# A change to a kernel

A Trainium2 kernel in raw Bass. Each change is traced through the code before it is run; then its result is given, and at the end why.

## The inputs

From the reference program:

~~~python
kernel_name = 'mk_flamingo_gated_d2_seqx_r8_9a86ac'
~~~

The reference program's inputs, by name, type and shape:

~~~text
x: float32 [4, 256, 256]
ctx_512: float32 [4, 256, 64]
g_xattn: float32 [2]
g_ffn: float32 [2]
L0_xattn_W0: float32 [8, 64, 32]
L0_xattn_a_self0: float32 [8, 32]
L0_xattn_a_neigh0: float32 [8, 32]
L0_xattn_b0: float32 [8, 32]
L0_xattn_W1: float32 [8, 256, 32]
L0_xattn_a_self1: float32 [8, 32]
L0_xattn_a_neigh1: float32 [8, 32]
L0_xattn_b1: float32 [8, 32]
L0_ffn_gate_w: float32 [704, 256]
L0_ffn_up_w: float32 [704, 256]
L0_ffn_down_w: float32 [256, 704]
L0_ffn_gate_s: float32 [704]
L0_ffn_up_s: float32 [704]
L0_ffn_down_s: float32 [256]
L1_xattn_Wq: float32 [64, 64]
L1_xattn_Wk: float32 [64, 64]
L1_xattn_gamma_raw: float32 []
L1_ffn_gate_w: float32 [8, 256]
L1_ffn_w1: float32 [8, 512, 256]
L1_ffn_w2: float32 [8, 256, 512]
L1_ffn_w3: float32 [8, 512, 256]
~~~

## The kernel

This version passes the check below. Parts that the changes do not touch are left out, as marked.

~~~python
from contextlib import ExitStack
import concourse.bass as bass
from concourse import mybir
F32, I32, U32, BF16 = mybir.dt.float32, mybir.dt.int32, mybir.dt.uint32, mybir.dt.bfloat16
ALU = mybir.AluOpType
ACT = mybir.ActivationFunctionType
AX = mybir.AxisListType
P = 128
B, N, C = 4, 256, 256
T = B * N // P
D = 64
H, FO = 8, 32
WX = H * FO + 2 * H
INTER = 704
IT = -(-INTER // P)
E, F = 8, 512
TOPK = max(1, int(N * 0.3))
ROUNDS = -(-TOPK // 8)
GUESS, AIM, SLOPE = 0.524, TOPK - 8, 100.0
HUGE = 2.0 ** 100
SLOTS = 2 * B * N
NB = SLOTS // P + E - 1
NL = NB + 2
PAIRS_MIN, PAIRS_MAX = SLOTS // P // 2, (NB - 1) // 2
PAD = 4096
HT = T // 2
HN = HT * P
EPS = 1e-5
BIG = 1e10
LEAD, ULPS, LOGIT = 2e4, 2.0 ** -21, 2000.0
def rows(ap):
    n = 1
    for s in ap.shape:
        n *= s
    flat = ap if len(ap.shape) == 1 else ap.rearrange("a b -> (a b)")
    return flat.rearrange("(a n) -> a n", a=1).to_broadcast([P, n])
def build(nc, x_in, ctx_in, ctxT_in, g_xattn, g_ffn, gamma, w0_in, w0T_in, b0_in, w1_in, w1T_in, a_in, b1_in,
          gw_in, uw_in, dw_in, gs_in, us_in, ds_in, wq_in, wk_in, rg_in, e1_in, e3_in, e2_in,
          out, force_general=False):
    xn3_dram = nc.dram_tensor("xn3_rows", [B * N, C], F32, kind="Internal").ap()
    ctx = ExitStack()
    with ctx:
        def sb(name, shape, dt=F32):
            return ctx.enter_context(nc.sbuf_tensor(name, shape, dt))
        def sem(name):
            return ctx.enter_context(nc.semaphore(name))
        PS = ctx.enter_context(nc.psum_tensor("PS", [P, 8, 512], F32))
        ident = sb("ident", [P, P])
        ones = sb("ones", [P, P])
        before = sb("before", [P, P])
        iota_p = sb("iota_p", [P, P])
        iota_e = sb("iota_e", [P, E])
        iota_q = sb("iota_q", [P, E])
        iota_b = sb("iota_b", [P, NL])
        token = sb("token", [P, 2, 2 * T])
        nhalf = sb("nhalf", [P, HT])
        x = sb("x", [P, T, C])
        ctx_s = sb("ctx_s", [P, T, D])
        ctxT = sb("ctxT", [D, B * N])
        w0x = sb("w0x", [D, WX])
        w1x = sb("w1x", [P, 2, WX])
        b0 = sb("b0", [P, 2])
        b1 = sb("b1", [P, C])
        gates = sb("gates", [P, 5])
        tg = sb("tg", [P, 5])
        cc = sb("cc", [P, 4])
        e1 = sb("e1", [P, E * 1024])
        e3 = sb("e3", [P, E * 1024])
        e2 = sb("e2", [P, E * 1024])
        gw = e1[:, 5 * 1024:5 * 1024 + 2 * INTER].rearrange("p (k n) -> p k n", k=2)
        uw = e3[:, 5 * 1024:5 * 1024 + 2 * INTER].rearrange("p (k n) -> p k n", k=2)
        dw = e2[:, 5 * 1024:5 * 1024 + IT * C].rearrange("p (k n) -> p k n", k=IT)
        gs = sb("gs", [P, IT])
        us = sb("us", [P, IT])
        hgs = sb("hgs", [P, IT])
        cgu = sb("cgu", [P, IT])
        dsr = sb("dsr", [P, C])
        wq = sb("wq", [D, D])
        wk = sb("wk", [D, D])
        rg = sb("rg", [P, 2, E])
        xr = x
        at = (7 * 1024, 3 * 1024)
        mask = [e1[:, a:a + 1024].rearrange("p (t c) -> p t c", t=HT) for a in (7 * 1024, 4 * 1024)]
        hot = [e3[:, a:a + 1024].rearrange("p (t c) -> p t c", t=HT) for a in at]
        hotT = [e2[:, a:a + 1024].rearrange("p (b m c) -> p b m c", b=2, m=2) for a in at]
        g0T = [sb("g0T", [D, HN]), e3[0:D, 4 * 1024:4 * 1024 + HN]]
        h0T = [sb("h0T", [P, 2, HN]), e2[:, 4 * 1024:5 * 1024].rearrange("p (k n) -> p k n", k=2)]
        feat = [sb("feat", [P, HT, WX]),
                e1[:, 2 * 1024:2 * 1024 + HT * WX].rearrange("p (t c) -> p t c", t=HT)]
        st0 = sb("st0", [P, T, 2 * H])
        zb = sb("zb", [P, HT * C])
        zc = sb("zc", [P, HT * C])
        xn = sb("xn", [P, HT, C])
        xnT = sb("xnT", [P, 2, 2, HN])
        th = sb("th", [P, 2, F])
        wbuf = sb("wbuf", [P, 2, F])
        hT = sb("hT", [P, IT, HN])
        w0T = wbuf[:, 0, 0:2 * D].rearrange("p (k n) -> p k n", k=2)
        avec = wbuf[:, 0, 2 * D:2 * D + 4 * 2 * H].rearrange("p (l k n) -> p l k n", l=2, k=2)
        w1T = wbuf[:, 1, :].rearrange("p (k n) -> p k n", k=2)
        z = [zb, zc]
        sim = sb("sim", [P, T, N])
        work = sb("work", [P, 2, N])
        a2 = sb("a2", [P, T, N])
        row_stat = sb("row_stat", [P, T, 6])
        row_mv = sb("row_mv", [P, T, 2])
        row_dev = sb("row_dev", [P, T])
        half_power = sb("half_power", [P, T])
        guess = sb("guess", [P, T])
        bar = sb("bar", [P, 4, T])
        signs = sb("signs", [P, T])
        step = sb("step", [P, T])
        above = sb("above", [P, T])
        top16 = sb("top16", [P, T, 16])
        found = sb("found", [P, 2, T])
        iota_16 = sb("iota_16", [P, 16])
        top8 = sb("top8", [P, 8])
        rs = sb("rs", [P, 3, HT])
        stat = sb("stat", [P, HT, 6])
        mv = sb("mv", [P, HT, 2])
        veps = sb("veps", [P, HT])
        rstd = sb("rstd", [P, HT])
        top = sb("top", [P, HT, 8])
        lead = sb("lead", [P, 2, HT])
        good = sb("good", [P, 2, HT + 2 * HT * 2 * H])
        gsm = sb("gsm", [P, 2 * HT * 2 * H])
        gmin = sb("gmin", [P, 2, 2])
        flag = sb("flag", [P, 3], I32)
        gctxT = sb("gctxT", [D, N])
        gfeat = feat[0][:, 0:2, :]
        gD = sb("gD", [P, 2, P])
        gEa = h0T[0][:, 0, :].rearrange("p (a n) -> p a n", a=2)
        gEb = h0T[0][:, 1, :].rearrange("p (a n) -> p a n", a=2)
        gnm = sb("gnm", [P, 2])
        gsum = sb("gsum", [P, 2])
        grs = sb("grs", [P, 2])
        gout = feat[0][:, 2:4, 0:C]
        sc = sb("sc", [P, T, E])
        mx8 = sb("mx8", [P, T, 8])
        ix8 = sb("ix8", [P, T, 8], U32)
        idxf = sb("idxf", [P, T, 2])
        O = sb("O", [P, 2, T, E])
        Os = sb("Os", [P, E, T])
        Dk = sb("Dk", [P, 2, T, E])
        Fk = sb("Fk", [P, 2, T, E])
        second = sb("second", [P, T, E])
        Ek = sb("Ek", [P, 2, T, E])
        ab = sb("ab", [P, T, E])
        mk = sb("mk", [P, 2 * T])
        nb = sb("nb", [P, E, E])
        nblk = sb("nblk", [P, E])
        incl = sb("incl", [P, E])
        base = sb("base", [P, E])
        one8 = sb("one8", [P, E])
        ecmp = sb("ecmp", [P, NL, E])
        which = ecmp[:, 0:T * 16 // E, :].rearrange("p a b -> p (a b)").rearrange("p (t n) -> p t n", t=T)
        eblk = sb("eblk", [P, NL])
        eoff = sb("eoff", [P, NL], I32)
        blocks = sb("blocks", [P, 2], I32)
        run = sb("run", [P, E, T])
        same_e = sb("same_e", [P, E, T])
        slf = sb("slf", [P, 2 * T])
        sli = sb("sli", [P, 2 * T], I32)
        sji = sb("sji", [P, 2 * T], I32)
        spi = sb("spi", [P, 2 * T], I32)
        sjf = sb("sjf", [P, 2 * T])
        spf = sb("spf", [P, 2 * T])
        RH = sb("RH", [P, 6, 2 * T, NL], BF16)
        places = sb("places", [P, 2 * T, P], BF16)
        parts = sb("parts", [P, 3, 2 * T], BF16)
        rest = sb("rest", [P, 2 * T])
        lst = sb("lst", [P, NL])
        tokens = sb("tokens", [P, NL])
        idsu = sb("idsu", [P, NL], U32)
        coef = sb("coef", [P, NL])
        gidx = [sb(f"gidx{q}", [P, 1], U32) for q in range(2)]
        sidx = [sb(f"sidx{q}", [P, 1], U32) for q in range(2)]
        xg = [zc[:, q * C:(q + 1) * C] for q in range(2)]
        hh = [hT[:, q, :] for q in range(2)]
        hhT = [hT[:, 2 + q, :] for q in range(2)]
        yv = [hT[:, 4, q * C:(q + 1) * C] for q in range(2)]
        xgT = [hT[:, 5, q * C:(q + 1) * C].rearrange("p (k n) -> p k n", k=2) for q in range(2)]
        x_loaded = [sem(f"x_loaded{h}") for h in range(2)]
        ctx_loaded = sem("ctx_loaded")
        qk_loaded = sem("qk_loaded")
        gates_loaded = sem("gates_loaded")
        logits_loaded = sem("logits_loaded")
        gat_loaded = sem("gat_loaded")
        ffn_loaded = sem("ffn_loaded")
        router_loaded = sem("router_loaded")
        experts_loaded = sem("experts_loaded")
        consts = sem("consts")
        gates_tanh = sem("gates_tanh")
        dve_done = sem("dve_done")
        act_done = sem("act_done")
        pool_done = sem("pool_done")
        pool_passed = sem("pool_passed")
        var_ready = sem("var_ready")
        rstd_ready = sem("rstd_ready")
        qk_done = sem("qk_done")
        qk_copied = sem("qk_copied")
        sim_done = sem("sim_done")
        sim_copied = sem("sim_copied")
        sig_ready = sem("sig_ready")
        row_var_ready = sem("row_var_ready")
        row_dev_ready = sem("row_dev_ready")
        guess_ready = sem("guess_ready")
        row_counted = sem("row_counted")
        found_ready = sem("found_ready")
        lost_counted = sem("lost_counted")
        lost_ready = sem("lost_ready")
        full_search = sem("full_search")
        a2_ready = sem("a2_ready")
        a2T_done = sem("a2T_done")
        x3_ready = sem("x3_ready")
        wa_done = sem("wa_done")
        wa_copied = sem("wa_copied")
        scales_ready = sem("scales_ready")
        st0_done = sem("st0_done")
        st0_copied = sem("st0_copied")
        hot_ready = sem("hot_ready")
        hotT_done = sem("hotT_done")
        hotT_copied = sem("hotT_copied")
        g0_done = sem("g0_done")
        g0_copied = sem("g0_copied")
        h0_done = sem("h0_done")
        h0_exp = sem("h0_exp")
        h0_ready = sem("h0_ready")
        feat_done = sem("feat_done")
        feat_copied = sem("feat_copied")
        out1_done = sem("out1_done")
        out1_read = sem("out1_read")
        out1_exp = sem("out1_exp")
        good_ready = sem("good_ready")
        graph_over = sem("graph_over")
        bad_counted = sem("bad_counted")
        flag_ready = sem("flag_ready")
        general = [sem(f"general{h}") for h in range(2)]
        xn_ready = sem("xn_ready")
        xnT_done = sem("xnT_done")
        xnT_copied = sem("xnT_copied")
        ffn_g_done = sem("ffn_g_done")
        ffn_u_done = sem("ffn_u_done")
        ffn_tanh = sem("ffn_tanh")
        ffn_h_ready = sem("ffn_h_ready")
        down_done = sem("down_done")
        down_read = sem("down_read")
        rows_stored = sem("rows_stored")
        out_stored = sem("out_stored")
        scores_done = sem("scores_done")
        scores_read = sem("scores_read")
        d_ready = sem("d_ready")
        ek_ready = sem("ek_ready")
        onehots_ready = sem("onehots_ready")
        count_done = sem("count_done")
        rank_done = sem("rank_done")
        rh_ready = sem("rh_ready")
        ph_ready = sem("ph_ready")
        eoff_ready = sem("eoff_ready")
        blocks_ready = sem("blocks_ready")
        list_done = sem("list_done")
        list_ready = sem("list_ready")
        coef_ready = sem("coef_ready")
        gidx_set = sem("gidx_set")
        gathered = [sem(f"gathered{q}") for q in range(2)]
        xgT_done = sem("xgT_done")
        xgT_copied = sem("xgT_copied")
        up1_done = sem("up1_done")
        up3_done = sem("up3_done")
        silu_tanh = sem("silu_tanh")
        w_ready = sem("w_ready")
        gated = sem("gated")
        hhT_done = sem("hhT_done")
        hhT_copied = sem("hhT_copied")
        y_done = sem("y_done")
        y_scaled = sem("y_scaled")
        sidx_set = sem("sidx_set")
        scattered = [sem(f"scattered{q}") for q in range(2)]
        CONSTS = 15
        BANK = (6, 4)
        WARM_UP = 12
        PARTS = ((0, HT), (HT, HT // 2), (HT + HT // 2, HT // 2))
        TURN_BANK = (6, 0, 2)
        SCHEDULE = ([("queries", 0), ("pick", 0), ("graph_hot", 0), ("pick", 1), ("graph_first", 0),
                     ("graph_hidden", 0), ("hidden_elu", 0), ("sims", 0), ("graph_hot", 1), ("spread", 0),
                     ("logits", 0),
                     ("scales", 0), ("graph_first", 1), ("count", 0), ("graph_feat", 0), ("move", 1),
                     ("graph_hidden", 1), ("hidden_elu", 1), ("count", 1), ("graph_out", 0),
                     ("graph_feat", 1), ("graph_elu", 0), ("move", 2), ("graph_out", 1),
                     ("graph_check", 0), ("norm_ffn", 0), ("turn_ffn", 0), ("graph_elu", 1), ("sigmoids", 0)]
                    + [("ffn_up", 0, 0), ("graph_check", 1), ("norm_ffn", 1), ("ffn_up", 0, 1), ("ffn_up", 0, 2),
                       ("turn_ffn", 1), ("ffn_up", 0, 3), ("lost", 0), ("ffn_up", 0, 4), ("ffn_up", 0, 5),
                       ("keep", 0), ("keep", 1)]
                    + [("ffn_down", 0), ("attn_stats", 0), ("ffn_up", 1, 0), ("kept", 0), ("attn", 0),
                       ("moe_stats", 0), ("ffn_up", 1, 1), ("norm_moe", 0), ("ffn_up", 1, 2), ("turn_moe", 0),
                       ("ffn_up", 1, 3), ("router", 0), ("ffn_up", 1, 4), ("choices", 0), ("ffn_up", 1, 5)]
                    + [("ffn_down", 1), ("attn_stats", 1), ("kept", 1), ("ffn_down", 2), ("attn_stats", 2), ("attn", 1),
                       ("moe_stats", 1), ("attn", 2), ("moe_stats", 2), ("norm_moe", 1), ("turn_moe", 1),
                       ("norm_moe", 2), ("turn_moe", 2), ("router", 1), ("router", 2), ("choices", 1),
                       ("choices", 2)])
        order = lambda names: {stage: n for n, stage in enumerate(s for s in SCHEDULE if s[0] in names)}
        LN = order(("pick", "norm_ffn", "attn_stats", "moe_stats"))
        XT = order(("turn_ffn", "turn_moe"))
        HEAD_STEPS = 12
        PRE_STEPS, MID_STEPS, POST_STEPS = 3, 7, 5
        BATCH_STEPS = PRE_STEPS + MID_STEPS + POST_STEPS + 2 * H * HEAD_STEPS
        def pairs_in_use(engine):
            engine.wait_ge(blocks_ready, 1)
            return engine.value_load(blocks[0:1, 1:2], min_val=PAIRS_MIN, max_val=PAIRS_MAX)
        block = ctx.enter_context(nc.Block())
        @block.sync
        def _(sp):
            xv = x_in.rearrange("(t p) c -> p t c", p=P)
            sp.dma_start(x[:, 0:HT, :], xv[:, 0:HT, :]).then_inc(x_loaded[0], 16)
            sp.dma_start(ctxT[:, :], ctxT_in).then_inc(qk_loaded, 16)
            sp.dma_start(ctx_s[:, :, :], ctx_in.rearrange("(t p) d -> p t d", p=P)).then_inc(ctx_loaded, 16)
            sp.dma_start(w0x[:, 0:H * FO], w0_in).then_inc(gat_loaded, 16)
            sp.dma_start(w1x[:, :, 0:H * FO], w1_in.rearrange("(k p) n -> p k n", p=P)).then_inc(gat_loaded, 16)
            sp.dma_start(b0[:, :], b0_in).then_inc(gat_loaded, 16)
            sp.dma_start(b1[:, :], rows(b1_in)).then_inc(gat_loaded, 16)
            sp.dma_start(x[:, HT:T, :], xv[:, HT:T, :]).then_inc(x_loaded[1], 16)
            full = INTER // P
            for w, src in ((gw, gw_in), (uw, uw_in)):
                sp.dma_start(w[:, :, :], src.rearrange("(k p) n -> p k n", p=P)).then_inc(ffn_loaded, 16)
            for v, src in ((gs, gs_in), (us, us_in)):
                sp.dma_start(v[:, :], src).then_inc(ffn_loaded, 16)
            sp.dma_start(dw[:, 0:full, :], dw_in[0:full * P, :].rearrange("(k p) n -> p k n", p=P))\
              .then_inc(ffn_loaded, 16)
            sp.dma_start(dw[0:INTER - full * P, full, :], dw_in[full * P:INTER, :]).then_inc(ffn_loaded, 16)
            sp.dma_start(dsr[:, :], rows(ds_in)).then_inc(ffn_loaded, 16)
            sp.dma_start(rg[:, :, :], rg_in.rearrange("(k p) n -> p k n", p=P)).then_inc(router_loaded, 16)
            def load_expert(e):
                for w, src in ((e1, e1_in), (e3, e3_in), (e2, e2_in)):
                    sp.dma_start(w[:, e * 1024:(e + 1) * 1024], src[e]).then_inc(experts_loaded, 16)
            for e in range(2):
                load_expert(e)
            sp.wait_ge(graph_over, 2)
            for e in (2, 3, 4, 7):
                load_expert(e)
            for p, (t, n) in enumerate(PARTS):
                if p == 1:
                    sp.wait_ge(down_done, len(PARTS))
                    load_expert(5)
                    load_expert(6)
                sp.wait_ge(x3_ready, p + 1)
                sp.dma_start(out.rearrange("(t p) c -> p t c", p=P)[:, t:t + n, :],
                             xr[:, t:t + n, :]).then_inc(out_stored, 16)
                sp.wait_ge(xn_ready, XT["turn_moe", p] + 1)
                sp.dma_start(xn3_dram.rearrange("(t p) c -> p t c", p=P)[:, t:t + n, :],
                             xn[:, t % HT:t % HT + n, :]).then_inc(rows_stored, 16)
            sp.wait_ge(out_stored, 16 * len(PARTS))
            sp.wait_ge(rows_stored, 16 * len(PARTS))
        @block.gpsimd
        def _(pool):
            done = [0]
            def own(ins):
                done[0] += 1
                ins.then_inc(pool_done, 1)
                pool.wait_ge(pool_done, done[0])
            pool.memset(ones[:, :], 1.0).then_inc(consts, 1)
            pool.memset(nhalf[:, :], -0.5).then_inc(consts, 1)
            pool.memset(one8[:, :], 1.0).then_inc(consts, 1)
            own(pool.memset(ident[:, :], 0.0))
            pool.affine_select(out=ident[:, :], in_=ident[:, :], compare_op=ALU.not_equal, fill=1.0,
                               base=0, pattern=[[-1, P]], channel_multiplier=1).then_inc(consts, 1)
            own(pool.memset(before[:, :], 1.0))
            pool.affine_select(out=before[:, :], in_=before[:, :], compare_op=ALU.is_gt, fill=0.0,
                               base=0, pattern=[[1, P]], channel_multiplier=-1).then_inc(consts, 1)
            small = dict(allow_small_or_imprecise_dtypes=True)
            pool.iota(iota_p[:, :], [[1, P]], base=0, channel_multiplier=0, **small).then_inc(consts, 1)
            pool.iota(iota_e[:, :], [[1, E]], base=0, channel_multiplier=0, **small).then_inc(consts, 1)
            pool.iota(iota_q[:, :], [[P, E]], base=0, channel_multiplier=0, **small).then_inc(consts, 1)
            pool.iota(iota_b[:, :], [[1, NL]], base=0, channel_multiplier=0, **small).then_inc(consts, 1)
            own(pool.memset(same_e[:, :, :], 1.0))
            pool.memset(same_e[:, :, 0], 0.0).then_inc(consts, 1)
            pool.iota(token[:, 0, :], [[0, 2], [1, T]], base=1, channel_multiplier=0, **small).then_inc(consts, 1)
            pool.iota(token[:, 1, :], [[0, 2 * T]], base=0, channel_multiplier=1, **small).then_inc(consts, 1)
            pool.memset(zc[:, 0:2 * C], 0.0).then_inc(consts, 1)
            pool.memset(half_power[:, :], 0.5).then_inc(consts, 1)
            pool.iota(iota_16[:, :], [[1, 16]], base=0, channel_multiplier=0, **small).then_inc(consts, 1)
            pool.wait_ge(consts, CONSTS)
            for (name, i), n in LN.items():
                if (name, i) == ("norm_ffn", 0):
                    pool.wait_ge(row_var_ready, 1)
                    pool.tensor_tensor(row_dev[:, :], row_mv[:, :, 1], half_power[:, :], ALU.pow)\
                        .then_inc(row_dev_ready, 1)
                first, tiles = (PARTS[i][0] % HT, PARTS[i][1]) if name in ("attn_stats", "moe_stats") else (0, HT)
                pool.wait_ge(var_ready, n + 1)
                pool.tensor_tensor(rstd[:, first:first + tiles], veps[:, first:first + tiles],
                                   nhalf[:, 0:tiles], ALU.pow).then_inc(rstd_ready, 1)
            def gather(j, q):
                pool.tensor_copy(gidx[q][:, :], idsu[:, bass.ds(j, 1)]).then_inc(gidx_set, 1)
                pool.wait_ge(gidx_set, j + 1)
                pool.sem_inc(pool_passed)
                pool.indirect_dma_start(
                    out=xg[q], out_offset=None, in_=xn3_dram,
                    in_offset=bass.IndirectOffsetOnAxis(ap=gidx[q][:, 0:1], axis=0),
                    bounds_check=bound, oob_is_err=False).then_inc(gathered[q], 16)
            def scatter(j, q):
                pool.tensor_copy(sidx[q][:, :], idsu[:, bass.ds(j, 1)]).then_inc(sidx_set, 1)
                pool.wait_ge(sidx_set, j + 1)
                pool.wait_ge(y_scaled, j + 1)
                pool.sem_inc(pool_passed)
                pool.indirect_dma_start(
                    out=out, out_offset=bass.IndirectOffsetOnAxis(ap=sidx[q][:, 0:1], axis=0),
                    in_=yv[q], in_offset=None,
                    bounds_check=bound, oob_is_err=False, compute_op=ALU.add).then_inc(scattered[q], 16)
            bound = pool.to_reg(B * N - 1)
            pool.wait_ge(list_ready, 1)
            pool.wait_ge(rows_stored, 16 * len(PARTS))
            pool.wait_ge(out_stored, 16 * len(PARTS))
            gather(0, 0)
            gather(1, 1)
            pool.wait_ge(xgT_done, 1)
            pool.wait_ge(gathered[0], 16)
            gather(2, 0)
            def pair(i, first=False):
                j = i * 2 + 1
                pool.wait_ge(xgT_done, j + 1)
                pool.wait_ge(gathered[1], i * 16 + 16)
                gather(j + 2, 1)
                if not first:
                    pool.wait_ge(scattered[1], i * 16)
                scatter(j - 1, 0)
                pool.wait_ge(xgT_done, j + 2)
                pool.wait_ge(gathered[0], i * 16 + 32)
                gather(j + 3, 0)
                pool.wait_ge(scattered[0], i * 16 + 16)
                scatter(j, 1)
            pair(0, first=True)
            pairs = pairs_in_use(pool)
            with pool.Fori(1, pairs) as i:
                pair(i)
            pool.wait_ge(scattered[1], pairs * 16)
            scatter(pairs * 2, 0)
            pool.wait_ge(scattered[0], pairs * 16 + 16)
            pool.wait_ge(gathered[0], pairs * 16 + 32)
        @block.scalar
        def _(act):
            copy = ACT.Copy
            act.dma_start(wq[:, :], wq_in).then_inc(qk_loaded, 16)
            act.dma_start(wk[:, :], wk_in).then_inc(qk_loaded, 16)
            act.dma_start(gates[:, 0:2], rows(g_xattn)).then_inc(gates_loaded, 16)
            act.dma_start(gates[:, 2:4], rows(g_ffn)).then_inc(gates_loaded, 16)
            act.dma_start(gates[:, 4:5], rows(gamma)).then_inc(gates_loaded, 16)
            act.dma_start(avec, a_in.rearrange("l (k p) n -> p l k n", p=P)).then_inc(logits_loaded, 16)
            act.dma_start(w0T, w0T_in.rearrange("(k p) n -> p k n", p=P)).then_inc(logits_loaded, 16)
            act.dma_start(w1T, w1T_in.rearrange("(k p) n -> p k n", p=P)).then_inc(logits_loaded, 16)
            act.wait_ge(gates_loaded, 48)
            act.activation(tg[:, 0:4], gates[:, 0:4], ACT.Tanh)
            act.activation(tg[:, 4:5], gates[:, 4:5], ACT.Tanh, scale=0.5).then_inc(gates_tanh, 1)
            def queries(h):
                for q in range(2):
                    act.wait_ge(qk_done, q + 1)
                    act.activation(th[0:D, q, :], PS[0:D, q, :], copy).then_inc(qk_copied, 1)
                for q in range(2):
                    act.wait_ge(qk_done, q + 3)
                    act.activation(hT[0:D, q, :], PS[0:D, 2 + q, :], copy).then_inc(qk_copied, 1)
            def sims(h):
                for q in range(4):
                    act.wait_ge(sim_done, q + 1)
                    act.activation(sim[:, 2 * q:2 * q + 2, :], PS[:, q, :].rearrange("p (a n) -> p a n", a=2),
                                   copy, scale=1.0 / 16.0).then_inc(sim_copied, 1)
            def logits(h):
                act.wait_ge(wa_done, 1)
                act.activation(w0x[:, H * FO:WX], PS[0:D, 0, 0:2 * H], copy)
                act.activation(w1x[:, :, H * FO:WX], PS[:, 0, 2 * H:6 * H].rearrange("p (k n) -> p k n", k=2),
                               copy).then_inc(wa_copied, 1)
                act.wait_ge(st0_done, 1)
                act.activation(st0[:, :, :], PS[:, 1, 0:T * 2 * H].rearrange("p (t n) -> p t n", t=T),
                               copy).then_inc(st0_copied, 1)
            def count(n):
                act.wait_ge(guess_ready, n + 1)
                for t in range(T):
                    ins = act.activation(a2[:, t, :], sim[:, t, :], ACT.Sign, bias=bar[:, n, t:t + 1],
                                         accum_out=signs[:, t:t + 1])
                ins.then_inc(row_counted, 1)
            def sigmoids(h):
                act.wait_ge(row_counted, 2)
                act.activation(a2[:, :, :], sim[:, :, :], ACT.Tanh, scale=0.5).then_inc(act_done, 1)
                act.wait_ge(act_done, 1)
                act.activation(a2[:, :, :], a2[:, :, :], copy, bias=1.0).then_inc(sig_ready, 1)
            def graph_hot(h):
                for b in range(2):
                    act.wait_ge(hotT_done, 2 * h + b + 1)
                    act.activation(hotT[h][:, b, :, :], PS[:, BANK[h] + b, :].rearrange("p (m n) -> p m n", m=2),
                                   copy).then_inc(hotT_copied, 1)
            def graph_first(h):
                act.wait_ge(g0_done, h + 1)
                act.activation(g0T[h][:, :], PS[0:D, BANK[h], :], copy).then_inc(g0_copied, 1)
            def graph_hidden(h):
                act.wait_ge(gat_loaded, 16 * 4)
                act.wait_ge(h0_done, h + 1)
                for k in range(2):
                    ins = act.activation(z[h][:, k * HN:(k + 1) * HN], PS[:, BANK[h] + k, :], ACT.Exp, bias=b0[:, k:k + 1])
                ins.then_inc(h0_exp, 1)
            def graph_feat(h):
                for i in range(HT):
                    act.wait_ge(feat_done, HT * h + i + 1)
                    act.activation(feat[h][:, i, :], PS[:, BANK[h] + i % 2, 0:WX], copy).then_inc(feat_copied, 1)
            def graph_out(h):
                act.wait_ge(out1_done, h + 1)
                act.activation(z[h][:, :], PS[:, BANK[h]:BANK[h] + 2, :].rearrange("p b n -> p (b n)"), ACT.Exp).then_inc(out1_exp, 1)
            def general_path(h):
                sem_g = general[h]
                with act.Fori(0, 2) as b:
                    start = b * BATCH_STEPS + 1
                    for at in (PRE_STEPS, PRE_STEPS + H * HEAD_STEPS + MID_STEPS):
                        with act.Fori(0, H) as hd:
                            act.wait_ge(sem_g, start + hd * HEAD_STEPS + (at + 6))
                            act.activation(gEa[:, 0, :], gEb[:, 0, :], ACT.Exp, bias=gnm[:, 0:1],
                                           accum_out=gsum[:, 0:1])
                            act.activation(gEa[:, 1, :], gEb[:, 1, :], ACT.Exp, bias=gnm[:, 1:2],
                                           accum_out=gsum[:, 1:2]).then_inc(sem_g, 1)
                        act.wait_ge(sem_g, start + (at + H * HEAD_STEPS + 2))
                        act.activation(gEb[:, :, :], gEa[:, :, :], ACT.Exp).then_inc(sem_g, 1)
                act.wait_ge(sem_g, 1 + 2 * BATCH_STEPS)
            def graph_check(h):
                act.wait_ge(flag_ready, h + 1)
                r = act.value_load(flag[0:1, h:h + 1], min_val=0, max_val=1)
                with act.If(r):
                    general_path(h)
            def turn_ffn(h):
                act.wait_ge(xnT_done, XT["turn_ffn", h] + 1)
                act.activation(xnT[:, h, :, :], PS[:, 6:8, :], copy).then_inc(xnT_copied, 1)
            def turn_moe(p):
                t, n = PARTS[p]
                bank, at = TURN_BANK[p], (t % HT) * P
                act.wait_ge(xnT_done, XT["turn_moe", p] + 1)
                act.wait_ge(ffn_u_done, IT * (t // HT + 1))
                act.activation(xnT[:, t // HT, :, at:at + n * P], PS[:, bank:bank + 2, 0:n * P], copy)\
                   .then_inc(xnT_copied, 1)
            def ffn_up(h, it):
                n = h * IT + it
                M = min(P, INTER - it * P)
                act.wait_ge(ffn_g_done, n + 1)
                if n == 0:
                    act.wait_ge(scales_ready, 1)
                if n >= 2:
                    act.wait_ge(ffn_h_ready, n - 1)
                act.activation(th[0:M, n % 2, :], PS[0:M, n % 2, :], ACT.Tanh,
                               scale=hgs[0:M, it:it + 1]).then_inc(ffn_tanh, 1)
            steps = dict(queries=queries, sims=sims, count=count, logits=logits, sigmoids=sigmoids, graph_hot=graph_hot, graph_first=graph_first,
                         graph_hidden=graph_hidden, graph_feat=graph_feat, graph_out=graph_out,
                         graph_check=graph_check, turn_ffn=turn_ffn, ffn_up=ffn_up, turn_moe=turn_moe)
            for name, *at in SCHEDULE:
                if name in steps:
                    steps[name](*at)
            act.wait_ge(d_ready, 1)
            act.activation(Ek[:, :, :, :].rearrange("p k t e -> p (k t e)"),
                           Dk[:, :, :, :].rearrange("p k t e -> p (k t e)"), ACT.Exp, scale=-1.0)\
               .then_inc(ek_ready, 1)
            def copy_xgT(j, q):
                act.wait_ge(xgT_done, j + 1)
                act.activation(xgT[q], PS[:, 4, q * 256:(q + 1) * 256].rearrange("p (k n) -> p k n", k=2),
                               copy).then_inc(xgT_copied, 1)
            def silu(j, q):
                act.wait_ge(up1_done, j + 1)
                act.activation(th[:, q, :], PS[:, q, :], ACT.Tanh, scale=0.5).then_inc(silu_tanh, 1)
            def copy_hhT(j, q):
                act.wait_ge(hhT_done, j + 1)
                act.activation(hhT[q], PS[:, 5, :], copy).then_inc(hhT_copied, 1)
            def scale_y(j, q):
                act.wait_ge(y_done, j + 1)
                act.wait_ge(coef_ready, 1)
                act.activation(yv[q], PS[:, 6 + q, 0:C], copy,
                               scale=coef[:, bass.ds(j, 1)]).then_inc(y_scaled, 1)
# ... lines 568 to 591 left out
        def _(dve):
            done = [0]
            def own(ins):
                done[0] += 1
                ins.then_inc(dve_done, 1)
                dve.wait_ge(dve_done, done[0])
            def mark(ins):
                done[0] += 1
                ins.then_inc(dve_done, 1)
                return done[0]
            def after(n):
                dve.wait_ge(dve_done, n)
            def stats(src, tiles=HT, at=0):
                for i in range(tiles):
                    ins = dve.bn_stats(stat[:, at + i, :], src[:, i, :])
                own(ins)
                for i in range(tiles):
                    ins = dve.bn_aggr(mv[:, at + i, :], stat[:, at + i, :])
                own(ins)
                dve.tensor_scalar(veps[:, at:at + tiles], mv[:, at:at + tiles, 1], EPS, None, ALU.add)\
                   .then_inc(var_ready, 1)
            def deviations(n):
                search(FILL.get(("deviation", n), 0))
                dve.wait_ge(rstd_ready, n + 1)
            FILL = {("norm_ffn", 0): 2, ("graph_elu", 1): 1, ("norm_ffn", 1): 1, ("ffn_up", 0, 0): 1,
                    ("ffn_up", 0, 1): 1, ("ffn_up", 0, 2): 1, ("ffn_up", 0, 3): 9}
            def half(t, h):
                return t[:, h * HT:(h + 1) * HT, :]
            def spread(h):
                dve.wait_ge(sim_copied, 4)
                for t in range(T):
                    ins = dve.bn_stats(row_stat[:, t, :], sim[:, t, :])
                own(ins)
                for t in range(T):
                    ins = dve.bn_aggr(row_mv[:, t, :], row_stat[:, t, :])
                ins.then_inc(row_var_ready, 1)
                dve.wait_ge(row_dev_ready, 1)
                own(dve.scalar_tensor_tensor(out=guess[:, :], in0=row_dev[:, :], scalar=-GUESS, in1=row_mv[:, :, 0],
                                             op0=ALU.mult, op1=ALU.subtract))
                dve.tensor_copy(bar[:, 0, :], guess[:, :]).then_inc(guess_ready, 1)
            def move(n):
                dve.wait_ge(row_counted, n)
                own(dve.tensor_scalar(step[:, :], signs[:, :], 0.5 / SLOPE, (N / 2 - AIM) / SLOPE, ALU.mult, ALU.add))
                own(dve.tensor_tensor(step[:, :], step[:, :], row_dev[:, :], ALU.mult))
                own(dve.tensor_tensor(guess[:, :], guess[:, :], step[:, :], ALU.subtract))
                dve.tensor_copy(bar[:, n, :], guess[:, :]).then_inc(guess_ready, 1)
            def below():
                own(dve.tensor_scalar(guess[:, :], guess[:, :], -1.0, None, ALU.mult))
                for t in range(0, T, 2):
                    pair = ((0, t), (1, t + 1))
                    for q, i in pair:
                        ins = dve.tensor_scalar(work[:, q, :], sim[:, i, :], guess[:, i:i + 1], 0.0, ALU.is_ge, ALU.add,
                                                accum_out=above[:, i:i + 1])
                        n = mark(ins)
                    after(n)
# ... lines 647 to 661 left out
                    after(n)
                own(dve.tensor_scalar(above[:, :], above[:, :], -1.0, float(TOPK - 1), ALU.mult, ALU.add))
                own(dve.tensor_tensor(which[:, :, :], iota_16[:, :].unsqueeze(1).to_broadcast([P, T, 16]),
                                      above[:, :].unsqueeze(2).to_broadcast([P, T, 16]), ALU.is_equal))
                own(dve.tensor_reduce(found[:, 0, :], which[:, :, :], AX.X, ALU.add))
                own(dve.tensor_tensor(which[:, :, :], which[:, :, :], top16[:, :, :], ALU.mult))
                own(dve.tensor_reduce(bar[:, 3, :], which[:, :, :], AX.X, ALU.add))
                own(dve.tensor_reduce(found[:, 1, 0:1], found[:, 0, :], AX.X, ALU.min))
                dve.tensor_scalar(found[:, 1, 1:2], found[:, 1, 0:1], -1.0, 1.0 if not force_general else 2.0,
                                  ALU.mult, ALU.add).then_inc(found_ready, 1)
                yield
            searching = below()
            STEPS = 2 * (T // 2) + 1
            steps_done = [0]
            def search(n):
                while n and steps_done[0] < STEPS:
                    next(searching)
                    steps_done[0] += 1
                    n -= 1
            def search_in_full():
                one = 2 * ROUNDS
                for t in range(T):
# ... lines 684 to 692 left out
                    k = (TOPK - 1) % 8
                    dve.tensor_copy(bar[:, 3, t:t + 1], top8[:, k:k + 1]).then_inc(full_search, 1)
                dve.wait_ge(full_search, T * one)
            def keep(h):
                if h == 0:
                    search(STEPS)
                    dve.wait_ge(lost_counted, 1)
                    dve.tensor_scalar(flag[:, 2:3], PS[:, 6, 0:1], 1.0, None, ALU.min).then_inc(lost_ready, 1)
                    dve.wait_ge(lost_ready, 1)
                    with dve.If(dve.value_load(flag[0:1, 2:3], min_val=0, max_val=1)):
                        search_in_full()
                    dve.wait_ge(sig_ready, 1)
                for t in range(h * HT, (h + 1) * HT):
                    dve.scalar_tensor_tensor(out=a2[:, t, :], in0=sim[:, t, :], scalar=bar[:, 3, t:t + 1],
                                             in1=a2[:, t, :], op0=ALU.is_ge, op1=ALU.mult).then_inc(a2_ready, 1)
            def pick(h):
# ... lines 709 to 730 left out
            def scales(h):
                dve.wait_ge(gates_tanh, 1)
                own(dve.tensor_scalar(cc[:, 0:1], tg[:, 4:5], 0.5, 0.5, ALU.mult, ALU.add))
                own(dve.tensor_scalar(cc[:, 1:2], cc[:, 0:1], -1.0, 1.0, ALU.mult, ALU.add))
                own(dve.tensor_tensor(cc[:, 2:3], cc[:, 1:2], tg[:, 1:2], ALU.mult))
                own(dve.tensor_scalar(cc[:, 3:4], cc[:, 0:1], tg[:, 1:2], 0.25, ALU.mult, ALU.mult))
                dve.wait_ge(ffn_loaded, 16 * 7)
                own(dve.tensor_scalar(hgs[:, :], gs[:, :], 0.5, None, ALU.mult))
                own(dve.tensor_tensor(cgu[:, :], hgs[:, :], us[:, :], ALU.mult))
                dve.tensor_scalar(dsr[:, :], dsr[:, :], tg[:, 2:3], None, ALU.mult).then_inc(scales_ready, 1)
            def hidden_elu(h):
                dve.wait_ge(h0_exp, h + 1)
                own(dve.tensor_scalar(z[h][:, :], z[h][:, :], 1.0, 1.0, ALU.min, ALU.subtract))
                for k in range(2):
                    ins = dve.scalar_tensor_tensor(out=h0T[h][:, k, :], in0=PS[:, BANK[h] + k, :],
                                                   scalar=b0[:, k:k + 1], in1=z[h][:, k * HN:(k + 1) * HN], op0=ALU.add, op1=ALU.max)
                ins.then_inc(h0_ready, 1)
# ... lines 748 to 761 left out
            def graph_elu(h):
                dve.wait_ge(out1_exp, h + 1)
                own(dve.tensor_scalar(z[h][:, :], z[h][:, :], 1.0, 1.0, ALU.min, ALU.subtract))
                own(dve.tensor_tensor(z[h][:, :], PS[:, BANK[h]:BANK[h] + 2, :].rearrange("p b n -> p (b n)"),
                                      z[h][:, :], ALU.max))
            def add_graph(h):
                xh = half(xr, h).rearrange("p t c -> p (t c)")
                dve.scalar_tensor_tensor(out=xh, in0=z[h][:, :], scalar=tg[:, 0:1], in1=xh,
                                         op0=ALU.mult, op1=ALU.add).then_inc(graph_over, 1)
                dve.wait_ge(graph_over, h + 1)
# ... lines 772 to 774 left out
                def step(at, ins):
                    ins.then_inc(g, 1)
# ... lines 777 to 844 left out
            def graph_check(h):
                dve.wait_ge(bad_counted, h + 1)
                dve.tensor_scalar(flag[:, h:h + 1], PS[:, 3, 0:1], 1.0, None, ALU.min).then_inc(flag_ready, 1)
                dve.wait_ge(flag_ready, h + 1)
                r = dve.value_load(flag[0:1, h:h + 1], min_val=0, max_val=1)
                with dve.If(r):
                    general_path(h)
                add_graph(h)
            def normalise(t, tiles):
                for i in range(t % HT, t % HT + tiles):
                    ins = dve.tensor_scalar(xn[:, i, :], xr[:, t - t % HT + i, :], mv[:, i, 0:1], rstd[:, i:i + 1],
                                            ALU.subtract, ALU.mult)
                return ins
            def norm_ffn(h):
                if h == 1:
                    dve.wait_ge(xnT_done, 1)
                stats(half(xr, h))
                deviations(LN["norm_ffn", h])
                normalise(h * HT, HT).then_inc(xn_ready, 1)
            def ffn_up(h, it):
                n = h * IT + it
                M = min(P, INTER - it * P)
                dve.wait_ge(ffn_tanh, n + 1)
                own(dve.scalar_tensor_tensor(out=wbuf[0:M, n % 2, :], in0=th[0:M, n % 2, :], scalar=1.0,
                                             in1=PS[0:M, n % 2, :], op0=ALU.add, op1=ALU.mult))
                dve.wait_ge(ffn_u_done, n + 1)
                if h == 1:
                    dve.wait_ge(down_done, 1)
                dve.scalar_tensor_tensor(out=hT[0:M, it, :], in0=wbuf[0:M, n % 2, :], scalar=cgu[0:M, it:it + 1],
                                         in1=PS[0:M, 2 + n % 2, :], op0=ALU.mult, op1=ALU.mult)\
                   .then_inc(ffn_h_ready, 1)
            def ffn_down(p):
                t, n = PARTS[p]
                bank = 4 + (t % HT) // 2
                y = z[t // HT][:, 0:n * C]
                xp = xr[:, t:t + n, :].rearrange("p t c -> p (t c)")
                dve.wait_ge(down_done, p + 1)
                dve.tensor_tensor(y.rearrange("p (t c) -> p t c", t=n),
                                  PS[:, bank:bank + n // 2, :].rearrange("p b (t c) -> p (b t) c", t=2),
                                  dsr[:, :].unsqueeze(1).to_broadcast([P, n, C]), ALU.mult).then_inc(down_read, 1)
                dve.wait_ge(down_read, p + 1)
                own(dve.tensor_tensor(xp, xp, y, ALU.add))
            def attn_stats(p):
                t, n = PARTS[p]
                stats(xr[:, t:t + n, :], n, t % HT)
            def attn(p):
                t, n = PARTS[p]
                deviations(LN["attn_stats", p])
                cols = slice(t % HT, t % HT + n)
# ... lines 894 to 908 left out
            def moe_stats(p):
                t, n = PARTS[p]
                stats(xr[:, t:t + n, :], n, t % HT)
            def norm_moe(p):
                t, n = PARTS[p]
                if p == 0:
                    dve.wait_ge(xnT_done, XT["turn_ffn", 1] + 1)
                else:
                    dve.wait_ge(rows_stored, 16)
                    dve.wait_ge(xnT_done, XT["turn_moe", 0] + 1)
                deviations(LN["moe_stats", p])
                normalise(t, n).then_inc(xn_ready, 1)
            def choices(p):
                t0, n = PARTS[p]
                dve.wait_ge(scores_done, p + 1)
                dve.tensor_copy(sc[:, t0:t0 + n, :], PS[:, TURN_BANK[p], 0:n * E].rearrange("p (t e) -> p t e", t=n))\
# ... lines 925 to 941 left out
            own(dve.tensor_copy(idxf[:, :, :], ix8[:, :, 0:2]))
            by_choice = lambda ap: ap.rearrange("p t k -> p k t").unsqueeze(3).to_broadcast([P, 2, T, E])
            flat4 = lambda a: a[:, :, :, :].rearrange("p k t e -> p (k t e)")
            both = lambda a: a.unsqueeze(1).to_broadcast([P, 2, T, E])
# ... lines 946 to 1029 left out
            for n in range(1, 3):
                ins = dve.tensor_tensor(coef[:, :], coef[:, :], PS[:, 7, n * NL:(n + 1) * NL], ALU.add)
                if n == 1:
                    own(ins)
            ins.then_inc(coef_ready, 1)
            def gate(j, me):
                dve.wait_ge(silu_tanh, j + 1)
                dve.scalar_tensor_tensor(out=wbuf[:, me, :], in0=th[:, me, :], scalar=1.0, in1=PS[:, me, :],
                                         op0=ALU.add, op1=ALU.mult).then_inc(w_ready, 1)
                dve.wait_ge(w_ready, j + 1)
                dve.wait_ge(up3_done, j + 1)
                dve.tensor_tensor(hh[me], wbuf[:, me, :], PS[:, 2 + me, :], ALU.mult).then_inc(gated, 1)
            gate(0, 0)
            def pair(i, first=False):
                for q in range(2):
                    j = i * 2 + (1 + q)
                    if q or not first:
                        dve.wait_ge(hhT_done, j - 1)
                    gate(j, (q + 1) % 2)
# ... lines 1049 to 1052 left out
        def _(pe):
            def queries(h):
                pe.wait_ge(qk_loaded, 48)
                for n, w in ((0, wq), (1, wk)):
                    for q in range(2):
                        pe.matmul(PS[0:D, 2 * n + q, :], w[:, :], ctxT[:, q * 512:(q + 1) * 512],
                                  start=True, stop=True).then_inc(qk_done, 1)
            def sims(h):
                pe.wait_ge(qk_copied, 4)
                for t in range(T):
                    b = t // 2
                    mm = pe.matmul(PS[:, t // 2, (t % 2) * N:(t % 2 + 1) * N],
                                   th[0:D, t // HT, (t % HT) * P:(t % HT + 1) * P],
                                   hT[0:D, b // 2, (b % 2) * N:(b % 2 + 1) * N], start=True, stop=True)
                    if t % 2:
                        mm.then_inc(sim_done, 1)
# ... lines 1069 to 1083 left out
            def graph_hot(h):
                for b in range(2):
                    pe.wait_ge(hot_ready, HT * h + 2 * b + 2)
                    for m in range(2):
                        for n in range(2):
                            mm = pe.transpose(PS[:, BANK[h] + b, m * 256 + n * P:m * 256 + (n + 1) * P],
                                              hot[h][:, 2 * b + n, m * P:(m + 1) * P], ident[:, :])
                    mm.then_inc(hotT_done, 1)
            def graph_first(h):
                pe.wait_ge(ctx_loaded, 16)
                pe.wait_ge(hotT_copied, 2 * h + 2)
                for b in range(2):
                    for m in range(2):
                        mm = pe.matmul(PS[0:D, BANK[h], b * 256:(b + 1) * 256], ctx_s[:, h * HT + 2 * b + m, :],
                                       hotT[h][:, b, m, :], start=(m == 0), stop=(m == 1))
                mm.then_inc(g0_done, 1)
            def graph_hidden(h):
                pe.wait_ge(g0_copied, h + 1)
                pe.wait_ge(gat_loaded, 16 * 4)
                for k in range(2):
                    mm = pe.matmul(PS[:, BANK[h] + k, :], w0x[:, k * P:(k + 1) * P], g0T[h][:, :], start=True, stop=True)
                mm.then_inc(h0_done, 1)
            def graph_feat(h):
                pe.wait_ge(h0_ready, h + 1)
                for i in range(HT):
                    if i >= 2:
                        pe.wait_ge(feat_copied, HT * h + i - 1)
                    for k in range(2):
                        mm = pe.matmul(PS[:, BANK[h] + i % 2, 0:WX], h0T[h][:, k, i * P:(i + 1) * P], w1x[:, k, :],
                                       start=(k == 0), stop=(k == 1))
                    mm.then_inc(feat_done, 1)
            def graph_out(h):
                pe.wait_ge(feat_copied, HT * (h + 1))
                for i in range(HT):
                    b, n = i // 2, i % 2
                    for m in range(2):
                        mm = pe.matmul(PS[:, BANK[h] + b, n * 256:(n + 1) * 256],
                                       hotT[h][:, b, m, n * P:(n + 1) * P],
                                       feat[h][:, 2 * b + m, 0:H * FO], start=(m == 0), stop=False)
                    mm = pe.matmul(PS[:, BANK[h] + b, n * 256:(n + 1) * 256], ones[0:1, :], b1[0:1, :],
                                   start=False, stop=True)
                mm.then_inc(out1_done, 1)
# ... lines 1126 to 1169 left out
            def graph_check(h):
                pe.wait_ge(good_ready, h + 1)
                pe.wait_ge(sim_copied, 4)
                pe.matmul(PS[:, 3, 0:1], ones[:, :], gmin[:, h, 1:2], start=True, stop=True).then_inc(bad_counted, 1)
                if h == 1:
                    pe.wait_ge(xnT_copied, 1)
                pe.wait_ge(flag_ready, h + 1)
                r = pe.value_load(flag[0:1, h:h + 1], min_val=0, max_val=1)
                with pe.If(r):
                    general_path(h)
            def turn_tokens(n, bank, at, tiles):
                pe.wait_ge(xn_ready, n + 1)
                for i in range(tiles):
                    for k in range(2):
                        mm = pe.transpose(PS[:, bank + k, i * P:(i + 1) * P], xn[:, at + i, k * P:(k + 1) * P],
                                          ident[:, :])
                mm.then_inc(xnT_done, 1)
            def turn_ffn(h):
                turn_tokens(XT["turn_ffn", h], 6, 0, HT)
                if h == 0:
                    pe.wait_ge(ffn_loaded, 16 * 7)
            def ffn_up(h, it):
                n = h * IT + it
                M = min(P, INTER - it * P)
# ... lines 1194 to 1202 left out
            def ffn_down(p):
                t, n = PARTS[p]
                pe.wait_ge(ffn_h_ready, IT * (t // HT + 1))
                if p == 1:
                    pe.wait_ge(down_read, 1)
                for i in range(t % HT, t % HT + n):
                    for it in range(IT):
                        K = min(P, INTER - it * P)
# ... lines 1211 to 1214 left out
            def lost(h):
                pe.wait_ge(xnT_copied, XT["turn_ffn", 1] + 1)
                pe.wait_ge(found_ready, 1)
                pe.matmul(PS[:, 6, 0:1], ones[:, :], found[:, 1, 1:2], start=True, stop=True).then_inc(lost_counted, 1)
            def kept(h):
                pe.wait_ge(xnT_copied, XT["turn_ffn", 1] + 1)
# ... lines 1221 to 1233 left out
            def turn_moe(p):
                t, n = PARTS[p]
                turn_tokens(XT["turn_moe", p], TURN_BANK[p], t % HT, n)
            def router(p):
                t, n = PARTS[p]
                pe.wait_ge(xnT_copied, XT["turn_moe", p] + 1)
                pe.wait_ge(router_loaded, 16)
                for i in range(n):
                    at = (t % HT + i) * P
                    for k in range(2):
                        mm = pe.matmul(PS[:, TURN_BANK[p], i * E:(i + 1) * E], xnT[:, t // HT, k, at:at + P],
                                       rg[:, k, :], start=(k == 0), stop=(k == 1))
                mm.then_inc(scores_done, 1)
            def open_clock_gate(n):
                for _ in range(n):
                    pe.matmul(PS[:, 7, 0:P], ones[:, :], ident[:, :], start=True, stop=True)
# ... lines 1250 to 1258 left out
            pe.wait_ge(onehots_ready, 1)
            pe.wait_ge(down_read, len(PARTS))
            Os_flat = Os[:, :, :].rearrange("p e t -> p (e t)")
            pe.matmul(PS[:, 4, 0:E * T], ones[:, :], Os_flat, start=True, stop=True).then_inc(count_done, 1)
            pe.matmul(PS[:, 5, 0:E * T], before[:, :], Os_flat, start=True, stop=True).then_inc(rank_done, 1)
            def block_list(v, first, n_cols):
                pe.wait_ge(rh_ready, v + 1)
                for n in range(2 * T):
                    if n % 4 == 0:
                        pe.wait_ge(ph_ready, n // 4 + 1)
                    mm = pe.matmul(PS[:, 6 + v, 0:n_cols * NL].rearrange("p (a b) -> p a b", a=n_cols),
                                   places[:, n, :], RH[:, first:first + n_cols, n, :],
                                   start=(n == 0), stop=(n == 2 * T - 1))
                mm.then_inc(list_done, 1)
            block_list(0, 1, 2)
            def turn_x(j, q):
                for k in range(2):
                    mm = pe.transpose(PS[:, 4, q * 256 + k * P:q * 256 + (k + 1) * P], xg[q][:, k * P:(k + 1) * P],
                                      ident[:, :])
                mm.then_inc(xgT_done, 1)
            def up(w, bank, q, at, ready):
                for k in range(2):
                    mm = pe.matmul(PS[:, bank + q, :], xgT[q][:, k, :], w[:, bass.ds(at + k * F, F)],
                                   start=(k == 0), stop=(k == 1))
                mm.then_inc(ready, 1)
            def turn_h(j, q):
                pe.wait_ge(gated, j + 1)
                for k in range(4):
                    mm = pe.transpose(PS[:, 5, k * P:(k + 1) * P], hh[q][:, k * P:(k + 1) * P], ident[:, :])
                mm.then_inc(hhT_done, 1)
            def down(j, q, at):
                pe.wait_ge(hhT_copied, j + 1)
                for k in range(4):
                    mm = pe.matmul(PS[:, 6 + q, 0:C], hhT[q][:, k * P:(k + 1) * P],
                                   e2[:, bass.ds(at + k * C, C)], start=(k == 0), stop=(k == 3))
                mm.then_inc(y_done, 1)
            def expert(j):
                return pe.value_load(eoff[0:1, bass.ds(j, 1)], min_val=0, max_val=(E - 1) * 1024)
# ... lines 1297 to 1309 left out
            def pair(i, first=False):
                for q in range(2):
# ... lines 1312 to 1327 left out
                    elif q:
                        pe.wait_ge(coef_ready, 1)
                    down(j - 1, other, last)
            pair(0, first=True)
# ... lines 1332 to 1338 left out
_OUT = "out_0_dram"
def kernel(**inputs):
# ... lines 1341 to 1345 left out
    def columns(v):
        return np.concatenate([v, np.zeros(pad, v.dtype)]).reshape(IT, P).T
    def by_head(layer):
        a = np.zeros((H, FO, 2, H), i["L0_xattn_a_self0"].dtype)
        for n, name in enumerate(("self", "neigh")):
            for h in range(H):
                a[h, :, n, h] = i[f"L0_xattn_a_{name}{layer}"][h]
        return a.reshape(H * FO, 2 * H)
    def expert(w, k):
        e, n, kp = w.shape
        return w.reshape(e, n, k, P).transpose(0, 3, 2, 1).reshape(e, P, k * n)
# ... lines 1357 to 1375 left out
    args = [nc.dram_tensor(k, v.shape, mybir.dt.from_np(v.dtype), kind="ExternalInput").ap()
            for k, v in arrays.items()]
    args.append(nc.dram_tensor(_OUT, [B * N, C], F32, kind="ExternalOutput").ap())
# ... lines 1379 to 1382 left out
~~~

## The check

Each version is built for the chip and then run in the instruction-level simulator with its race detector on. The run must end, and the outputs must be finite and agree with the reference within bounds. A version can fail by a data race, a semaphore race, a deadlock, NaN or inf, wrong values, a read of memory that it has not written, or a refusal by the build. The simulator fills memory that was never written with NaN and refuses most reads of bytes that still belong to an earlier tile.

## Change 1, to the kernel above

~~~diff
--- before.py
+++ after.py
@@ -44,6 +44,7 @@
             return ctx.enter_context(nc.sbuf_tensor(name, shape, dt))
         def sem(name):
             return ctx.enter_context(nc.semaphore(name))
+        dbg = nc.dram_tensor("dbg", [P, 10, T], F32, kind="ExternalOutput").ap()
         PS = ctx.enter_context(nc.psum_tensor("PS", [P, 8, 512], F32))
         ident = sb("ident", [P, P])
         ones = sb("ones", [P, P])
@@ -350,6 +351,10 @@
                              xn[:, t % HT:t % HT + n, :]).then_inc(rows_stored, 16)
             sp.wait_ge(out_stored, 16 * len(PARTS))
             sp.wait_ge(rows_stored, 16 * len(PARTS))
+            sp.wait_ge(coef_ready, 1)
+            for n,tt in enumerate((above[:,:], guess[:,:], bar[:,0,:], bar[:,1,:],bar[:,2,:],bar[:,3,:],signs[:,:],row_dev[:,:],found[:,0,:],found[:,1,:])):
+                sp.dma_start(dbg[:, n, :], tt).then_inc(out_stored,16)
+            sp.wait_ge(out_stored, 16 * len(PARTS)+160)
         @block.gpsimd
         def _(pool):
             done = [0]
~~~

### Trace

1. The diff, hunk by hunk.
- Hunk 1: adds a DRAM tensor `dbg` of shape [128, 10, 8] F32, kind ExternalOutput (`T = 4*256//128 = 8`).
- Hunk 2: on the sync queue, after the two final waits, adds `sp.wait_ge(coef_ready, 1)`, ten DMAs from SBUF (`above`, `guess`, `bar[:,0..3,:]`, `signs`, `row_dev`, `found[:,0,:]`, `found[:,1,:]`) into `dbg[:, n, :]`, each `then_inc(out_stored,16)`, and a wait for `out_stored` at 48 + 160 = 208.

2. Legality and shapes. Each source is [128, 8] F32 in SBUF and each destination `dbg[:, n, :]` is [128, 8] F32 in DRAM, with a contiguous last dimension of 32 bytes. There is no cast and no PSUM operand, and the destinations n = 0..9 are disjoint. No SBUF is added. The lines of `kernel` that collect the outputs are left out.

3. Can the new waits be met? `coef_ready` is incremented once by the vector engine: `ins.then_inc(coef_ready, 1)`. The way to it needs `rows_stored` (16 in `norm_moe`, 48 on the pool queue) and `out_stored` at 48, and all six of those DMAs are issued before the new wait. No `wait_ge` of another engine counts on the sync queue after that. The last wait counts 3 + 10 DMAs = 13 × 16 = 208, which equals the value waited for, so no deadlock arises.

4. Can the new increments meet an older wait on `out_stored`? There are two waiters at 48. The sync queue's own wait precedes the new DMAs. The pool queue has `pool.wait_ge(out_stored, 16 * len(PARTS))` after `list_ready`. The question is whether the pool could pass at 48 on a mix of old and new increments. The new DMAs are issued only after `sp.wait_ge(out_stored, 16 * len(PARTS))` has passed, when only the three `out` stores can have counted. So the value 48 is always reached by those three stores, and later increments only raise it. A detector might still object that increments to 64..208 are not ordered with the pool's wait, if `coef_ready` does not follow that wait. This is a possible semaphore complaint, but the wait is a lower bound already satisfied by the right DMAs.

5. Are the reads ordered after the writers?
- `row_dev`: written by the pool, `then_inc(row_dev_ready, 1)`, waited by the vector engine in `spread`.
- `signs`: written by the scalar engine in `count(0)` and `count(1)`; `move(2)` waits `row_counted` at 2.
- `guess`, `above`, `bar[:,3,:]`, `found[:,0,:]`, `found[:,1,0:1]`: written under `own(...)`, so complete before the vector engine goes on. `search_in_full` ends with a wait on `full_search`.
- `bar[:,0,:]` and `bar[:,1,:]`: increments of `guess_ready`, waited by `count(0)` and `count(1)`, then back through `row_counted`.
- `bar[:,2,:]`: written in `move(2)` with the third increment of `guess_ready`; the printed waits go only to 2. Its order rests on later vector instructions completing, with `own` waits between, before `coef_ready`. The Trainium skill, "PSUM — Partial Sum Buffer", states that the vector queue is strict FIFO and that engine-attached increments fire on completion, which makes this a weak suspicion.
- `found[:,1,1:2]`: `found_ready`, waited by `lost`, back through `lost_counted` in `keep(0)`.
No printed line writes these buffers after `coef_ready`.

6. Is every byte read written? `above`: `accum_out=above[:, i:i + 1]` for t = 0, 2, 4, 6 covers i = 0..7. `signs`: t = 0..7. `guess`, `row_dev`: whole. `bar`: row 0 in `spread`, rows 1 and 2 in `move(1)` and `move(2)`, row 3 by `tensor_reduce(bar[:, 3, :], ...)`. `found[:, 0, :]`: whole, by `tensor_reduce(found[:, 0, :], which...)`. Nine of the ten sources are covered.

7. The tenth source, n = 9, is `found[:,1,:]`, eight columns. Its printed writers are `tensor_reduce(found[:, 1, 0:1], found[:, 0, :], AX.X, ALU.min)` and `tensor_scalar(found[:, 1, 1:2], found[:, 1, 0:1], ...)`. These fill columns 0 and 1. Its readers before the change took column 0 and, in `lost`, column 1. `found` is its own `sb` allocation, not a view of another tensor, and no printed memset names it. Lines of `below` and `search_in_full` are left out; the row serves as two scalars in every printed use. Columns 2..7, 24 bytes on each of 128 partitions, are read by the tenth DMA without a writer.

8. Forecast. The read in step 7 occurs on every schedule, and ranks above the possible complaints of steps 4 and 5. The NaN fill would reach `dbg[:, 9, 2:8]`, but the read of unwritten memory comes first. `out` is untouched by the change, so the version still computes the right result. The run is expected to fail at the tenth DMA on never-written columns of `found[:,1,:]`.

Verdict before the run: it reads memory that it has not written, or goes out of bounds (chance of passing: 17 in 100).

### Result

The version read memory that it had not written, or went out of bounds.

~~~text
RuntimeError: Attempt to read data for sbuf tensor found (id: 60) accessed memory that's partially uninitialized
~~~

## Trying a fix

Step 7 found this fault: the tensor `found` of the message is the source `found[:,1,:]` at n = 9, partially uninitialized in columns 2..7. The repair can write the whole row; filling it on the vector queue, before its two scalars, also keeps `dbg[:, 9, :]` finite.

~~~diff
--- before.py
+++ after.py
@@ -672,4 +672,5 @@
                 own(dve.tensor_tensor(which[:, :, :], which[:, :, :], top16[:, :, :], ALU.mult))
                 own(dve.tensor_reduce(bar[:, 3, :], which[:, :, :], AX.X, ALU.add))
+                own(dve.memset(found[:, 1, :], 0.0))
                 own(dve.tensor_reduce(found[:, 1, 0:1], found[:, 0, :], AX.X, ALU.min))
                 dve.tensor_scalar(found[:, 1, 1:2], found[:, 1, 0:1], -1.0, 1.0 if not force_general else 2.0,
~~~

The memset writes all eight columns, and `own` makes it complete before columns 0 and 1 are overwritten; `found_ready` and `coef_ready` follow, so the tenth DMA reads only written bytes. `own` counts the extra `dve_done` increment itself. What remains is an ordering complaint that the read error may have hidden, about the later `out_stored` increments. These look ordered, behind the three stores that the pool's wait counts. Chance of passing: 84 in 100.

The patched version passed the check.

The run confirms that a written row 1 of `found` ends the failure and that no ordering complaint lay behind it; the patched version was not run on a chip. The patch cures the fault: all ten sources stay in the dump, and `dbg[:, 9, 2:8]` now holds defined zeros. It costs one vector instruction with its wait. Copying only `found[:,1,0:2]` is another place to mend, but leaves those columns of `dbg` unwritten.

## Why change 1 failed

The rule comes from the check: the source of a DMA like this one must cover only written bytes. The kernel before the change was protected because its printed reads of row 1 take only `found[:, 1, 0:1]` and, in `lost`, `found[:, 1, 1:2]`.

The printed code answers the chip question for the unpatched version (not run), apart from the left-out lines of `kernel` that collect the outputs: the read stays inside `found`, the leftover bytes reach only `dbg[:, 9, 2:8]`, and no printed line reads `dbg`, so `out` is unaffected.

The trace in hindsight. Step 7 decided it. One claim of step 3 is unsupported: no printed line puts the pool queue's waits for `rows_stored` and `out_stored` at 48 on the way to `coef_ready`, and step 4 itself leaves that order open. The conclusion of step 3 holds either way, since the six stores are issued before the new wait.

Step 7 rested on the left-out lines of `below` and `search_in_full` not writing columns 2..7; the message and the repair bear out that the row was not wholly written, though neither names the columns.

The doubt of step 4 falls away by rule: an increment that a wait did not count is safe when it is ordered after the increments that the wait counted, and the sync queue's own wait at 48 orders it so. The patched version keeps the ten increments of `out_stored` up to 208 and the read of `bar[:,2,:]`, so steps 4 and 5 raise no complaint in the simulator. Step 5 joined queue order and completion increments for `bar[:,2,:]`, which is an inference; the pass does not settle it for a chip. The pass also settles the question that step 2 left open about the extra output `dbg`.

To carry over. When a change adds a read, such as a debug dump of whole rows of small scratch tensors, list each source's writers and compare the columns written with the columns read; a row used as two scalars may be only partly written.
